# A change to a kernel

A Trainium2 kernel in raw Bass. Each change is traced through the code before it is run; then its result is given, and at the end why.

## The inputs

From the reference program:

~~~python
kernel_name = 'mk_xattn_ffn_d4_seqx_r4_e07c26'
~~~

The reference program's inputs, by name, type and shape:

~~~text
x: float32 [2, 1024, 256]
ctx_1024: float32 [2, 77, 256]
mask_BxSxS2_bk1: bool [2, 1024, 77]
mask_BxS2_bk0: bool [2, 77]
L0_xattn_Wq: float32 [16, 16, 64]
L0_xattn_bq: float32 [16, 64]
L0_xattn_Wk: float32 [16, 16, 64]
L0_xattn_bk: float32 [16, 64]
L0_xattn_Wv: float32 [16, 16, 64]
L0_xattn_bv: float32 [16, 64]
L0_xattn_Wo: float32 [256, 1024]
L0_xattn_bo: float32 [256]
L0_ffn_router_w: float32 [64, 256]
L0_ffn_w_gate: float32 [64, 256, 192]
L0_ffn_w_up: float32 [64, 256, 192]
L0_ffn_w_down: float32 [64, 192, 256]
L0_ffn_ws_gate_up: float32 [256, 384]
L0_ffn_ws_down: float32 [192, 256]
L1_xattn_Wq: float32 [256, 256]
L1_xattn_bq: float32 [256]
L1_xattn_Wk: float32 [256, 256]
L1_xattn_bk: float32 [256]
L1_xattn_Wv: float32 [256, 256]
L1_xattn_bv: float32 [256]
L1_xattn_Wo: float32 [256, 256]
L1_xattn_bo: float32 [256]
L1_ffn_wqkv: float32 [2, 256, 1536]
L1_ffn_q_scale: float32 [2, 64]
L1_ffn_k_scale: float32 [2, 64]
L1_ffn_wo: float32 [2, 512, 256]
L1_ffn_ln_g: float32 [2, 256]
L1_ffn_ln_b: float32 [2, 256]
L1_ffn_w1: float32 [2, 256, 1364]
L1_ffn_b1: float32 [2, 1364]
L1_ffn_w2: float32 [2, 682, 256]
L1_ffn_b2: float32 [2, 256]
L2_xattn_Wq: float32 [256, 256]
L2_xattn_bq: float32 [256]
L2_xattn_Wk: float32 [256, 256]
L2_xattn_bk: float32 [256]
L2_xattn_Wv: float32 [256, 256]
L2_xattn_bv: float32 [256]
L2_xattn_Wo: float32 [256, 256]
L2_xattn_bo: float32 [256]
L2_ffn_Wg: float32 [256, 8]
L2_ffn_W1: float32 [8, 256, 1024]
L2_ffn_b1: float32 [8, 1024]
L2_ffn_W2: float32 [8, 1024, 256]
L2_ffn_b2: float32 [8, 256]
L3_xattn_Wq: float32 [256, 1024]
L3_xattn_Wkv: float32 [256, 2048]
L3_xattn_Wo: float32 [1024, 256]
L3_xattn_bo: float32 [256]
L3_ffn_Wg: float32 [256, 8]
L3_ffn_bg: float32 [8]
L3_ffn_W1: float32 [8, 256, 1024]
L3_ffn_b1: float32 [8, 1024]
L3_ffn_W2: float32 [8, 1024, 256]
L3_ffn_b2: float32 [8, 256]
~~~

## The kernel

This version passes the check below. Parts that the changes do not touch are left out, as marked.

~~~python
from contextlib import ExitStack
import numpy as np
import concourse.bass as bass
from concourse import mybir
F32 = mybir.dt.float32
BF16 = mybir.dt.bfloat16
U8 = mybir.dt.uint8
U32 = mybir.dt.uint32
I32 = mybir.dt.int32
ALU = mybir.AluOpType
ACT = mybir.ActivationFunctionType
AX = mybir.AxisListType.X
P = 128
B, S, D = 2, 1024, 256
T = B * S // P
# ... lines 16 to 34 left out
def pipeline(eng, n, *phases, peel=0):
    lead = max(lag for lag, _ in phases) + peel
    lead += lead % 2
    def step(s, u):
        for lag, body in phases:
            if not isinstance(s, int) or 0 <= s - lag < n:
                body(s - lag, (u - lag) % 2)
    for s in range(lead):
        step(s, s % 2)
    pairs = max(n - lead, 0) // 2
    if pairs:
        with eng.Fori(0, pairs, 1) as i:
            for u in range(2):
                step(i * 2 + (lead + u), u)
    for s in range(lead + 2 * pairs, n + max(lag for lag, _ in phases)):
        step(s, s % 2)
# ... lines 51 to 313 left out
def load_x(nc, k, block, after=None):
# ... lines 315 to 319 left out
def attention(nc, k, a, d):
# ... lines 321 to 324 left out
    with ExitStack() as ctx:
# ... lines 326 to 346 left out
        score_ps = [s.bank(f"score{g}") for g in range(3)]
# ... lines 348 to 378 left out
        with nc.Block() as block:
# ... lines 380 to 382 left out
            def _(sp):
# ... lines 384 to 392 left out
                if a.mask == "tokens":
# ... lines 394 to 398 left out
                    pipeline(sp, T, (0, load))
# ... lines 400 to 402 left out
            def _(dve):
# ... lines 404 to 433 left out
                def maxima(t, u):
# ... lines 435 to 454 left out
                    def done(name):
                        dve.wait_ge(renormed.sem, renormed.at(t, name))
                    dve.wait_ge(added.sem, added.at(t, "stats"))
                    stand_alone(dve, dve_waited)
                    nc.vector.tensor_copy(st6[u][:, :], row(k.stats, t)).then_inc(renormed.sem, 1)
                    done("copy")
                    stand_alone(dve, dve_waited)
                    nc.vector.bn_aggr(mv[u][:, :], st6[u][:, :]).then_inc(renormed.sem, 1)
                    done("aggr")
                    stand_alone(dve, dve_waited)
                    nc.vector.tensor_copy(col(k.mean, t), mv[u][:, 0:1]).then_inc(renormed.sem, 1)
                    nc.vector.tensor_scalar(col(k.var, t), mv[u][:, 1:2], LN_EPS, None, ALU.add).then_inc(renormed.sem, 1)
                def renorm(t, u):
                    dve.wait_ge(powered.sem, powered.at(t, "powered"))
                    dve.wait_ge(returned.sem, returned.at(t - 2, "returned"))
                    nc.vector.tensor_scalar(xm[u][:, :], row(k.x, t), col(k.mean, t), col(k.rstd, t),
                                            ALU.subtract, ALU.mult).then_inc(renormed.sem, 1)
                def log(t, u):
                    e = ahead.m.e
                    if isinstance(t, int) and t == 0:
                        dve.wait_ge(ahead.router_in, 16 * ahead.router_n)
                    dve.wait_ge(routed.sem, routed.at(t, "routed"))
                    if ahead.m.cap is None:
                        nc.vector.tensor_tensor(row(ahead.logits, t), out_ps[:, D:D + e], ahead.bias[:, :], ALU.add).then_inc(logged.sem, 1)
                    else:
                        stand_alone(dve, dve_waited)
                        nc.vector.tensor_copy(row(ahead.logits, t), out_ps[:, D:D + e]).then_inc(logged.sem, 1)
                masks = [(2, mask_scores if a.mask == "tokens" else mask_keys)] if a.mask else []
                if ahead:
                    for st in (renormed, logged):
                        dve.sem_inc(st.sem, 2 * st.n)
                    pipeline(dve, T, (0, norm), (7, log), (5, renorm), *masks, (2, maxima), (4, restat), (3, add), (2, scale))
                else:
                    pipeline(dve, T, (0, norm), *masks, (2, maxima), (2, scale), (3, add))
            if ahead:
                @block.gpsimd
                def _(pool):
                    pool.sem_inc(powered.sem, 2)
                    def power(t, u):
                        pool.wait_ge(renormed.sem, renormed.at(t, "eps"))
                        nc.gpsimd.tensor_tensor(col(k.rstd, t), col(k.var, t), k.minus_half[:, 0:1], ALU.pow).then_inc(powered.sem, 1)
                    pipeline(pool, T, (0, power))
            @block.scalar
            def _(act):
                for st in (copied, exped, p_copied):
                    act.sem_inc(st.sem, 2 * st.n)
                def copy_x(t, u):
                    act.wait_ge(turned.sem, turned.at(t, "turned"))
                    act.wait_ge(scored.sem, scored.at(t - 2, scored.names[-1]))
                    nc.scalar.copy(xn_t[u][:, :, :], turned_ps[:, 0:D].rearrange("p (c n) -> p c n", c=DC)).then_inc(copied.sem, 1)
                def exp(t, u):
                    act.wait_ge(p_turned.sem, p_turned.at(t - 2, p_turned.names[-1]))
                    for g, (h0, h1) in enumerate(a.groups):
                        act.wait_ge(maxed.sem, maxed.at(t, f"g{g}"))
                        for h in range(h0, h1):
                            last = nc.scalar.activation(probs[u][:, h * J:(h + 1) * J], score_ps[g][:, (h - h0) * J:(h - h0 + 1) * J], ACT.Exp,
                                                        bias=mx[u][:, h:h + 1], accum_out=total[u][:, h:h + 1])
                        last.then_inc(exped.sem, 1)
                def copy_p(t, u):
                    for q, cs in enumerate(quads):
                        act.wait_ge(p_turned.sem, p_turned.at(t, f"q{q}"))
                        if q == 0:
                            act.wait_ge(mixed.sem, mixed.at(t - 2, "mixed"))
                        whole = [c for c in cs if a.chunks[c][1] == P]
                        last = None
                        if whole:
                            last = nc.scalar.copy(probs_t[u][:, whole[0]:whole[-1] + 1, :],
                                                  pt_ps[q][:, 0:len(whole) * P].rearrange("p (c n) -> p c n", n=P))
                        for c in cs:
                            if a.chunks[c][1] < P:
                                n = a.chunks[c][1]
                                last = nc.scalar.copy(probs_t[u][0:n, c, :], pt_ps[q][0:n, (c - cs[0]) * P:(c - cs[0] + 1) * P])
                        last.then_inc(p_copied.sem, 1)
                def recopy(t, u):
                    act.wait_ge(returned.sem, returned.at(t, "returned"))
                    act.wait_ge(routed.sem, routed.at(t - 2, "routed"))
                    x_t = turned_ps[:, 0:D].rearrange("p (c n) -> p c n", c=DC)
                    if ahead.m is M0:
                        nc.scalar.copy(ahead.xn_t[:, :, bass.ts(t, P)], x_t)
# ... lines 534 to 540 stand in the diff
            def _(pe):
                for st in (turned, scored, p_turned, mixed):
                    pe.sem_inc(st.sem, 2 * st.n)
                def turn(t, u):
                    pe.wait_ge(normed.sem, normed.at(t, "normed"))
                    pe.wait_ge(copied.sem, copied.at(t - 1, "copied"))
                    if ahead and (not isinstance(t, int) or t >= 6):
                        pe.wait_ge(recopied.sem, recopied.at(t - 6, "recopied"))
                    for c in range(DC):
                        last = nc.tensor.transpose(turned_ps[:, c * P:(c + 1) * P], xn[u][:, c * P:(c + 1) * P], k.ident[:, :])
                    last.then_inc(turned.sem, 1)
                def return_x(t, u):
                    pe.wait_ge(renormed.sem, renormed.at(t, "xm"))
                    pe.wait_ge(copied.sem, last_but(copied, t, 5, "copied"))
                    pe.wait_ge(recopied.sem, recopied.at(t - 1, "recopied"))
                    for c in range(DC):
                        last = nc.tensor.transpose(turned_ps[:, c * P:(c + 1) * P], xm[u][:, c * P:(c + 1) * P], k.ident[:, :])
                    last.then_inc(returned.sem, 1)
                def route_x(t, u):
                    if isinstance(t, int) and t == 0:
                        pe.wait_ge(ahead.router_in, 16 * ahead.router_n)
                    pe.wait_ge(recopied.sem, recopied.at(t, "recopied"))
                    pe.wait_ge(added.sem, last_but(added, t, 3, "x"))
                    pe.wait_ge(logged.sem, logged.at(t - 1, "logged"))
                    for c in range(DC):
                        last = nc.tensor.matmul(out_ps[:, D:D + ahead.m.e], xm_t[u][:, c, :], ahead.wr[:, c, :], start=c == 0, stop=c == DC - 1)
                    last.then_inc(routed.sem, 1)
                def score(t, u):
                    pe.wait_ge(copied.sem, copied.at(t, "copied"))
                    b = t // TB
                    if isinstance(t, int) and t == 0:
                        pe.wait_ge(c3_in, 16)
                        if not first:
                            pe.wait_ge(fold_in, 16)
                    for g, (h0, h1) in enumerate(a.groups):
                        width = (h1 - h0) * J
                        pe.wait_ge(exped.sem, exped.at(t - 1, f"g{g}"))
                        nc.tensor.matmul(score_ps[g][:, 0:width], k.ones3[:, :], c3[:, bass.ds(b * a.hj + h0 * J, width)],
                                         start=True, stop=False, skip_group_check=True)
                        for c in range(DC):
                            hs = [h for h in range(h0, h1) if c in a.blocks[h]]
                            if hs:
                                last = nc.tensor.matmul(score_ps[g][:, (hs[0] - h0) * J:(hs[-1] + 1 - h0) * J].rearrange("p (h j) -> p h j", j=J),
                                                        xn_t[u][:, c, :], fold[:, hs[0]:hs[-1] + 1, bass.ds(b, 1), c, :].rearrange("p h o j -> p h (o j)"),
                                                        start=False, stop=True, skip_group_check=True)
                        last.then_inc(scored.sem, 1)
                def turn_p(t, u):
                    pe.wait_ge(scaled.sem, scaled.at(t, "probs"))
                    for q, cs in enumerate(quads):
                        pe.wait_ge(p_copied.sem, p_copied.at(t - 1, f"q{q}"))
                        for c in cs:
                            c0, n = a.chunks[c]
                            last = nc.tensor.transpose(pt_ps[q][0:n, (c - cs[0]) * P:(c - cs[0] + 1) * P],
                                                       probs[u][:, c0:c0 + n], k.ident[:, :])
                        last.then_inc(p_turned.sem, 1)
                def mix(t, u):
                    b = t // TB
                    if isinstance(t, int) and t == 0:
                        pe.wait_ge(vw_in, 16 * nch)
                    pe.wait_ge(added.sem, added.at(t - 1, "x"))
                    if ahead and (not isinstance(t, int) or t >= 4):
                        pe.wait_ge(logged.sem, logged.at(t - 4, "logged"))
                    nc.tensor.matmul(out_ps[:, 0:D], k.ones3[:, :], c3[:, B * a.hj:], start=True, stop=False)
                    for q, cs in enumerate(quads):
                        pe.wait_ge(p_copied.sem, p_copied.at(t, f"q{q}"))
                        for c in cs:
                            n = a.chunks[c][1]
                            last = nc.tensor.matmul(out_ps[:, 0:D], probs_t[u][0:n, c, :],
                                                    vw[0:n, bass.ds(b, 1), c, :].rearrange("p o n -> p (o n)"),
                                                    start=False, stop=c == nch - 1)
                    last.then_inc(mixed.sem, 1)
# ... lines 612 to 618 stand in the diff
    def __init__(self, name, e, top, hidden, cap, tile, ntiles, act, group):
        self.name, self.e, self.top, self.hidden, self.cap, self.tile = name, e, top, hidden, cap, tile
        self.stride = ntiles // e * tile
        self.ntiles, self.act, self.group = ntiles, act, group
        self.rows = ntiles * tile
M0 = Experts("m0", 64, 8, 192, 128, P, 64, ACT.Silu, 4)
M2 = Experts("m2", 8, 2, 1024, 538, 108, 40, ACT.Gelu_apprx_tanh, 8)
M3 = Experts("m3", 8, 2, 1024, None, P, 2 * T + 8, ACT.Gelu, 8)
NOWHERE = 100000.0
TOP_EPS = 1e-12
def route(nc, k, m, d, r):
    shared = m is M0
    E, K, G = m.e, m.top, m.group
    groups = T // G
    F = m.hidden
    HC, HP = 2, F // 2
    N = G * P
    with ExitStack() as ctx:
        s = Scope(k, ctx, m.name + "r")
        lg, pr = r.ahead.logits, s.sb("pr", [P, G, E])
        mx, tot, inv = s.sb("mx", [P, G]), s.sb("tot", [P, G]), s.sb("inv", [P, G])
        top, idx, idxf = s.sb("top", [P, G, 8]), s.sb("idx", [P, G, 8], U32), s.sb("idxf", [P, G, K])
        onehot, picked = s.sb("onehot", [P, G, K, E]), s.sb("picked", [P, G, K, E])
        mask, cum = s.pair("mask", [P, G, E]), s.pair("cum", [P, G + 1, E])
        pos, over, kept, slotf = (s.sb(n, [P, G, K]) for n in ("pos", "over", "kept", "slotf"))
        tsum, tmax, tinv, wk = s.sb("tsum", [P, G]), s.sb("tmax", [P, G]), s.sb("tinv", [P, G]), s.sb("wk", [P, G, K])
        y_ps, pos_ps = [s.bank("y0"), s.bank("y1")], s.bank("pos")
        gu_ps = s.bank("gu", 2048)
        if shared:
            wgu, wd = s.sb("wgu", [P, DC, 2 * F]), s.sb("wd", [HP, HC, D])
            gate, h_t = s.sb("gate", [HP, HC, N]), s.pair("ht", [HP, HC, N])
        if m.cap is not None:
            xs, slot = s.pair("xs", [P, G, D]), s.pair("slot", [P, G, K], U32)
        loaded, cleared, waited, pool_waited = s.sem("loaded"), s.sem("cleared"), s.sem("waited"), s.sem("poolwaited")
        scattered = s.lasting_sems("scattered")
        nload = 2 * shared
        shifted, exped = s.steps("shifted", "max", "sub"), s.steps("exped")
        ranked = s.steps("ranked", "sum", "inv", "prob", "top", "idx", "idxf", "onehot", "mask", *(f"cum{j}" for j in range(G)))
        counted = s.steps("counted")
        placed = s.steps("placed", "picked", "pos", "tsum", "tmax", "tinv", "wk", "kept", "over", "slotf", "slot", "rows", "slots", "weights")
        gu_made, gated, hidden, y_made, added = (s.steps(n) for n in ("gumade", "gated", "hidden", "ymade", "added"))
        def per_e(ap):
            return ap.rearrange("p g k -> p (g k)").unsqueeze(2).broadcast_to([P, G * K, E])
        with nc.Block() as block:
            @block.sync
            def _(sp):
                for n0, n1 in r.old_runs:
                    sp.sem_clear(range(n0, n1))
                if shared:
                    sp.dma_start(wgu[:, :, :], d["sgu"].rearrange("(c p) f -> p c f", p=P)).then_inc(loaded, 16)
                    sp.dma_start(wd[:, :, :], d["sd"].rearrange("(c p) f -> p c f", p=HP)).then_inc(loaded, 16)
                if m is not M0:
                    for e in range(E):
                        sp.dma_start(r.w2[:, e, :, :], d["w2"][e].rearrange("(c p) f -> p c f", p=P)).then_inc(r.w_in, 16)
            @block.gpsimd
            def _(pool):
                if m.cap is None:
                    return
                pool.wait_ge(r.zeroed, 16 * r.nzero)
                def scatter(c, u):
                    pool.wait_ge(placed.sem, placed.at(c, "rows"))
                    stand_alone(pool, pool_waited)
                    for j in range(G):
                        for i in range(K):
                            nc.gpsimd.indirect_dma_start(r.xbuf[:, :], bass.IndirectOffsetOnAxis(slot[u][:, j, i:i + 1], 0), xs[u][:, j, :], None,
                                                         bounds_check=m.rows - 1, oob_is_err=False).then_inc(scattered[u], 16)
                pipeline(pool, groups, (0, scatter))
                for u in range(2):
                    pool.wait_ge(scattered[u], 16 * G * K * (groups // 2))
            @block.vector
            def _(dve):
                for st in (shifted, ranked, placed, hidden, added):
                    dve.sem_inc(st.sem, 2 * st.n)
                nc.vector.memset(cum[0][:, 0, :], 0.0).then_inc(cleared, 1)
                dve.wait_ge(cleared, 1)
                def rank(c, u):
                    def done(name):
                        dve.wait_ge(ranked.sem, ranked.at(c, name))
                    lgc = lg[:, bass.ts(c, G), :]
# ... lines 698 to 778 left out
                if shared:
                    pipeline(dve, groups, (0, rank), (0, place), (1, hide), (1, add), peel=2)
                else:
                    pipeline(dve, groups, (0, rank), (0, place), peel=2)
                dve.wait_ge(placed.sem, placed.at(groups - 1, "weights"))
            @block.scalar
            def _(act):
                for st in (exped, gated):
                    act.sem_inc(st.sem, 2 * st.n)
                def exp(c, u):
# ... lines 789 to 795 left out
                pipeline(act, groups, *([(0, exp)] + [(0, silu)] * shared))
            @block.tensor
            def _(pe):
# ... lines 799 to 823 left out
                if shared:
                    pipeline(pe, groups, (0, count), (0, gate_up), (1, down))
                else:
                    pipeline(pe, groups, (0, count))
# ... lines 828 to 833 left out
def lay_out_slots(nc, k, m, r, pos_ps, scattered):
    E, K = m.e, m.top
    with ExitStack() as ctx:
# ... lines 837 to 845 left out
        with nc.Block() as block:
            @block.vector
            def _(dve):
# ... lines 849 to 881 left out
                pipeline(dve, T, (0, prepare), peel=2)
            @block.gpsimd
            def _(pool):
# ... lines 885 to 892 left out
                pipeline(pool, T, (0, scatter))
                for u in range(2):
                    pool.wait_ge(scattered[u], 16 * K * (T // 2))
def narrow_experts(nc, k, m, d, r):
# ... lines 897 to 899 left out
    with ExitStack() as ctx:
# ... lines 901 to 911 left out
        with nc.Block() as block:
            @block.sync
            def _(sp):
# ... lines 915 to 925 left out
                pipeline(sp, npair, (0, load_x), (1, load_w))
            @block.gpsimd
            def _(pool):
# ... lines 929 to 931 left out
                pipeline(pool, npair, (0, store))
# ... lines 933 to 935 left out
            def _(pe):
                for st in (turned, gu_made, y_made):
                    pe.sem_inc(st.sem, 2 * st.n)
                def turn(q, u):
# ... lines 940 to 966 left out
                pipeline(pe, npair, (0, turn), (3, down), (1, gate_up))
            @block.scalar
            def _(act):
                for st in (gated, copied):
                    act.sem_inc(st.sem, 2 * st.n)
                def copy_x(q, u):
# ... lines 973 to 980 left out
                pipeline(act, npair, (0, copy_x), (1, silu))
            @block.vector
            def _(dve):
# ... lines 984 to 994 left out
                pipeline(dve, npair, (3, copy_y), (1, hide), peel=2)
def wide_experts(nc, k, m, d, r):
    HC, R = m.hidden // P, m.tile
    with ExitStack() as ctx:
# ... lines 999 to 1012 left out
        with nc.Block() as block:
            @block.sync
            def _(sp):
# ... lines 1016 to 1024 left out
                pipeline(sp, m.ntiles, (0, load), (3, store))
# ... lines 1026 to 1028 left out
            def _(pe):
# ... lines 1030 to 1033 left out
                def turn(t, u):
# ... lines 1035 to 1059 left out
                pipeline(pe, m.ntiles, (0, turn), (1, up), (2, down))
            @block.scalar
            def _(act):
# ... lines 1063 to 1073 left out
                pipeline(act, m.ntiles, (0, activate))
            @block.vector
            def _(dve):
# ... lines 1077 to 1079 left out
                def copy_x(t, u):
# ... lines 1081 to 1093 left out
                pipeline(dve, m.ntiles, (0, copy_w1), (0, copy_x), (3, add_b2))
def combine(nc, k, m, r, jobs):
    K = m.top
    G = 8 // K
    with ExitStack() as ctx:
# ... lines 1099 to 1105 left out
        with nc.Block() as block:
            @block.gpsimd
            def _(pool):
# ... lines 1109 to 1118 left out
                pipeline(pool, T // G, (0, gather))
            @block.vector
            def _(dve):
# ... lines 1122 to 1142 left out
                pipeline(dve, T // G, (0, index), (1, add), peel=2)
            if m is M3:
# ... lines 1145 to 1148 left out
                def _(sp):
# ... lines 1150 to 1152 left out
                    pipeline(sp, T // G, (0, store))
# ... lines 1154 to 1164 left out
        r.iota, r.before, r.ones = k.iota, k.before, k.ones
# ... lines 1166 to 1194 left out
    here, before = t + (t // TB + 1), t + t // TB
# ... lines 1196 to 1198 left out
def local_attention(nc, k, d, l, y_in, y_out, lo):
    with ExitStack() as ctx:
# ... lines 1201 to 1212 left out
        score_ps = [s.bank(f"score{j}") for j in range(4)]
# ... lines 1214 to 1227 left out
        nload = 4 + 4
        with nc.Block() as block:
            @block.sync
            def _(sp):
                for i, n in enumerate(("cosq", "sinq", "cosk", "sink")):
                    sp.dma_start(tables[i][:, :, :], d[n].rearrange("(w p) e -> p w e", p=P)).then_inc(loaded, 16)
                for i, n in enumerate(("qs", "qs_turned", "ks", "ks_turned")):
                    sp.dma_start(scales[:, i, :], d[n][l].partition_broadcast(P)).then_inc(loaded, 16)
                for u in range(2):
                    sp.sem_inc(h_in[u], 16)
                def load(t, u):
                    sp.wait_ge(turned.sem, turned.at(t - 2, "turned"))
                    y_shift(sp, h[u], y_in, t, h_in[u])
                    if isinstance(t, int) and t == 0:
                        lo.load_forward(sp, l)
                pipeline(sp, T, (0, load), peel=2)
            @block.gpsimd
            def _(pool):
                pool.sem_inc(powered.sem, 2)
                pool.wait_ge(ready, 2)
                def power(t, u):
                    pool.wait_ge(roped.sem, roped.at(t, "clamp"))
                    nc.gpsimd.tensor_tensor(inv_norm[u][:, :], clamped[u][:, :], k.minus_half[:, :], ALU.pow).then_inc(powered.sem, 1)
                pipeline(pool, T, (0, power))
            @block.vector
            def _(dve):
                for st in (roped, maxed, o_scaled, added):
                    dve.sem_inc(st.sem, 2 * st.n)
                nc.vector.memset(k_t[1][:, :, :], 0.0).then_inc(ready, 1)
                nc.vector.memset(v[1][:, :], 0.0).then_inc(ready, 1)
                dve.wait_ge(loaded, 16 * nload)
                for i in range(4):
                    nc.vector.tensor_tensor(tables[i][:, :, :], tables[i][:, :, :],
                                            scales[:, i, :].unsqueeze(1).broadcast_to([P, TB, LD]), ALU.mult).then_inc(ready, 1)
                dve.wait_ge(ready, 6)
                def table(i, t, half=None):
                    e0, e1 = (0, LD) if half is None else (half * 32, half * 32 + 32)
                    return tables[i][:, bass.ts(t % TB, 1), e0:e1].broadcast_to([P, LH, e1 - e0])
                def rope(t, u):
                    def done(name):
                        dve.wait_ge(roped.sem, roped.at(t, name))
                    for i, n in enumerate("qk"):
                        dve.wait_ge(squared.sem, squared.at(t, n))
                        nc.vector.tensor_reduce(ss[u][:, i * LH:(i + 1) * LH], squares[u][:, i, :].rearrange("p (h e) -> p h e", h=LH),
                                                AX, ALU.add).then_inc(roped.sem, 1)
                    done("ssk")
                    nc.vector.tensor_scalar(clamped[u][:, :], ss[u][:, :], NORM_EPS2, None, ALU.max).then_inc(roped.sem, 1)
                    for i, (n, ps) in enumerate((("q", q_ps), ("k", k_ps))):
                        src = ps[:, :].rearrange("p (h e) -> p h e", h=LH)
                        nc.vector.tensor_tensor(cosed[:, i, :, :], src, table(2 * i, t), ALU.mult).then_inc(roped.sem, 1)
                        for half in range(2):
                            nc.vector.tensor_tensor(sined[:, i, :, half * 32:half * 32 + 32], src[:, :, 32 - half * 32:64 - half * 32],
                                                    table(2 * i + 1, t, half), ALU.mult).then_inc(roped.sem, 1)
                        done(f"{n}sin1")
                        if i == 0:
                            dve.wait_ge(qk_turned.sem, qk_turned.at(t - 2, "k"))
                        nc.vector.tensor_tensor(qk[u][:, i, :].rearrange("p (h e) -> p h e", h=LH), cosed[:, i, :, :], sined[:, i, :, :],
                                                ALU.add).then_inc(roped.sem, 1)
                    done("k")
                    dve.wait_ge(powered.sem, powered.at(t, "powered"))
                    keys = qk[u][:, 1, :].rearrange("p (h e) -> p h e", h=LH)
                    nc.vector.tensor_tensor(keys, keys, inv_norm[u][:, LH:2 * LH].unsqueeze(2).broadcast_to([P, LH, LD]),
                                            ALU.mult).then_inc(roped.sem, 1)
                def maxima(t, u):
                    dve.wait_ge(exped.sem, exped.at(t - 2, "3"))
                    for j, (h0, h1) in enumerate(SCORE_BANKS):
                        dve.wait_ge(scored.sem, scored.at(t, f"{j}"))
                        nc.vector.tensor_reduce(mx[u][:, h0:h1 + 1:2], score_ps[j][:, :].rearrange("p (h e) -> p h e", h=2), AX, ALU.max).then_inc(maxed.sem, 1)
                        dve.wait_ge(maxed.sem, maxed.at(t, f"max{j}"))
                        nc.vector.scalar_tensor_tensor(nb[u][:, h0:h1 + 1:2], mx[u][:, h0:h1 + 1:2], -1.0, inv_norm[u][:, h0:h1 + 1:2],
                                                       ALU.mult, ALU.mult).then_inc(maxed.sem, 1)
                def scale_o(t, u):
                    dve.wait_ge(exped.sem, exped.at(t, "3"))
                    nc.vector.reciprocal(inv[u][:, :], total[u][:, :]).then_inc(o_scaled.sem, 1)
                    dve.wait_ge(o_scaled.sem, o_scaled.at(t, "inv"))
                    dve.wait_ge(mixed.sem, mixed.at(t, "mixed"))
                    dve.wait_ge(o_turned.sem, o_turned.at(t - 2, "oturned"))
                    nc.vector.tensor_tensor(o[u][:, :].rearrange("p (h e) -> p h e", h=LH), c_ps[:, :].rearrange("p (h e) -> p h e", h=LH),
                                            inv[u][:, :].unsqueeze(2).broadcast_to([P, LH, LD]), ALU.mult).then_inc(o_scaled.sem, 1)
# ... lines 1307 to 1313 stand in the diff
                    act.sem_inc(st.sem, 2 * st.n)
                def copy_h(t, u):
                    act.wait_ge(turned.sem, turned.at(t, "turned"))
                    act.wait_ge(projected.sem, projected.at(t - 2, "v"))
                    nc.scalar.copy(h_t[u][:, :, :], c_ps[:, 0:D].rearrange("p (c n) -> p c n", c=DC)).then_inc(copied.sem, 1)
                def copy_o(t, u):
                    act.wait_ge(o_turned.sem, o_turned.at(t, "oturned"))
                    act.wait_ge(made.sem, made.at(t - 2, "made"))
                    nc.scalar.copy(o_t[u][:, :, :], v_ps[:, :].rearrange("p (c n) -> p c n", c=4)).then_inc(o_copied.sem, 1)
                def copy_qk(t, u):
                    act.wait_ge(qk_turned.sem, qk_turned.at(t, "q"))
                    act.wait_ge(scored.sem, scored.at(t - 1, "3"))
                    nc.scalar.copy(q_t[u][:, :, :], q_ps[:, :].rearrange("p (c n) -> p c n", c=4)).then_inc(qk_copied.sem, 1)
                    act.wait_ge(qk_turned.sem, qk_turned.at(t, "k"))
                    nc.scalar.copy(k_t[u][:, :, :], k_ps[:, :].rearrange("p (c n) -> p c n", c=4)).then_inc(qk_copied.sem, 1)
                def exp(t, u):
                    act.wait_ge(p_turned.sem, p_turned.at(t - 2, "3"))
                    act.wait_ge(o_scaled.sem, o_scaled.at(t - 2, "inv"))
                    for j, pair in enumerate(SCORE_BANKS):
                        act.wait_ge(maxed.sem, maxed.at(t, f"bias{j}"))
                        for i, hh in enumerate(pair):
                            last = nc.scalar.activation(probs[u][:, hh, :], score_ps[j][:, i * 2 * P:(i + 1) * 2 * P], ACT.Exp,
                                                        bias=nb[u][:, hh:hh + 1], scale=inv_norm[u][:, hh:hh + 1],
                                                        accum_out=total[u][:, hh:hh + 1])
                        last.then_inc(exped.sem, 1)
                def square(t, u):
                    for i, (n, ps) in enumerate((("q", q_ps), ("k", k_ps))):
                        act.wait_ge(projected.sem, projected.at(t, n))
                        act.wait_ge(roped.sem, roped.at(t - 2, "ssk"))
                        nc.scalar.activation(squares[u][:, i, :], ps[:, :], ACT.Square).then_inc(squared.sem, 1)
                def copy_p(t, u):
                    act.wait_ge(mixed.sem, mixed.at(t - 2, "mixed"))
                    for j, (h0, h1) in enumerate(SCORE_BANKS):
                        act.wait_ge(p_turned.sem, p_turned.at(t, f"{j}"))
                        nc.scalar.copy(probs_t[u][:, h0:h1 + 1:2, :, :].rearrange("p h w n -> p h (w n)"),
                                       score_ps[j][:, :].rearrange("p (h n) -> p h n", h=2)).then_inc(p_copied.sem, 1)
                def copy_v(t, u):
                    act.wait_ge(projected.sem, projected.at(t, "v"))
                    act.wait_ge(mixed.sem, mixed.at(t - 1, "mixed"))
                    nc.scalar.copy(v[u][:, :], v_ps[:, :]).then_inc(v_copied.sem, 1)
                pipeline(act, T, (1, copy_qk), (2, copy_o), (0, copy_h), (1, exp), (0, square), (1, copy_p), (0, copy_v))
            @block.tensor
            def _(pe):
                for st in (turned, projected, qk_turned, scored, p_turned, mixed, o_turned, made):
                    pe.sem_inc(st.sem, 2 * st.n)
                pe.wait_ge(lo.attention_in[l], 32)
                pe.wait_ge(ready, 2)
                def turn(t, u):
                    pe.wait_ge(h_in[u], (t - u) * 24 + 64)
                    pe.wait_ge(o_scaled.sem, o_scaled.at(t - 2, "o"))
                    for c in range(DC):
                        last = nc.tensor.transpose(c_ps[:, c * P:(c + 1) * P], h[u][:, c * P:(c + 1) * P], k.ident[:, :])
                    last.then_inc(turned.sem, 1)
                def project(t, u):
                    pe.wait_ge(copied.sem, copied.at(t, "copied"))
                    for i, ps in enumerate((q_ps, k_ps, v_ps)):
                        if i < 2:
                            pe.wait_ge(qk_copied.sem, qk_copied.at(t - 1, "qk"[i]))
                        else:
                            pe.wait_ge(added.sem, added.at(t - 2, "added"))
                        for c in range(DC):
                            last = nc.tensor.matmul(ps[:, :], h_t[u][:, c, :], wqkv[:, c, i * INNER:(i + 1) * INNER],
                                                    start=c == 0, stop=c == DC - 1)
                        last.then_inc(projected.sem, 1)
                def turn_qk(t, u):
                    pe.wait_ge(roped.sem, roped.at(t, "k"))
                    for i, ps in enumerate((q_ps, k_ps)):
                        if i == 1:
                            pe.wait_ge(roped.sem, roped.at(t, "knorm"))
                        for c in range(4):
                            last = nc.tensor.transpose(ps[:, c * P:(c + 1) * P], qk[u][:, i, c * P:(c + 1) * P], k.ident[:, :])
                        last.then_inc(qk_turned.sem, 1)
                def score(t, u):
                    pe.wait_ge(qk_copied.sem, qk_copied.at(t, "k"))
                    first = 1 - (t % TB + (TB - 1)) // TB
                    for j in range(4):
                        pe.wait_ge(p_copied.sem, p_copied.at(t - 1, f"{j}"))
                        nc.tensor.matmul(score_ps[j][:, :], lo.ident16[:, :], lo.shut[:, bass.ts(first, 1), :].rearrange("p o n -> p (o n)"),
                                         start=True, stop=False, skip_group_check=True)
                    for j0 in (0, 2):
                        for i in range(2):
                            for j in (j0, j0 + 1):
                                hh = SCORE_BANKS[j][i]
                                p0 = LD * (hh % 2)
                                for w, kt in enumerate((k_t[1 - u], k_t[u])):
                                    c0 = i * 2 * P + w * P
                                    last = nc.tensor.matmul(score_ps[j][:, c0:c0 + P], q_t[u][p0:p0 + LD, hh // 2, :], kt[p0:p0 + LD, hh // 2, :],
                                                            start=False, stop=True, skip_group_check=True)
                                if i == 1:
                                    last.then_inc(scored.sem, 1)
                def turn_p(t, u):
                    for j, pair in enumerate(SCORE_BANKS):
                        pe.wait_ge(exped.sem, exped.at(t, f"{j}"))
                        for i, hh in enumerate(pair):
                            for w in range(2):
                                c0 = i * 2 * P + w * P
                                last = nc.tensor.transpose(score_ps[j][:, c0:c0 + P], probs[u][:, hh, w * P:(w + 1) * P], k.ident[:, :])
                        last.then_inc(p_turned.sem, 1)
                def mix(t, u):
                    pe.wait_ge(v_copied.sem, v_copied.at(t, "vcopied"))
                    pe.wait_ge(copied.sem, copied.at(t + 1, "copied") if not isinstance(t, int) or t + 1 < T else copied.at(t, "copied"))
                    for j, pair in enumerate(SCORE_BANKS):
                        pe.wait_ge(p_copied.sem, p_copied.at(t, f"{j}"))
                        for hh in pair:
                            for w, vw in enumerate((v[1 - u], v[u])):
                                last = nc.tensor.matmul(c_ps[:, hh * LD:(hh + 1) * LD], probs_t[u][:, hh, w, :], vw[:, hh * LD:(hh + 1) * LD],
                                                        start=w == 0, stop=w == 1)
                    last.then_inc(mixed.sem, 1)
                def turn_o(t, u):
                    pe.wait_ge(o_scaled.sem, o_scaled.at(t, "o"))
                    pe.wait_ge(v_copied.sem, v_copied.at(t + 1, "vcopied") if not isinstance(t, int) or t + 1 < T else v_copied.at(t, "vcopied"))
                    for c in range(4):
                        last = nc.tensor.transpose(v_ps[:, c * P:(c + 1) * P], o[u][:, c * P:(c + 1) * P], k.ident[:, :])
                    last.then_inc(o_turned.sem, 1)
                def output(t, u):
                    pe.wait_ge(o_copied.sem, o_copied.at(t, "ocopied"))
# ... lines 1430 to 1436 stand in the diff
        nch = len(HID_CHUNKS)
        nb = nch // 2
        w1g = s.sb("w1g", [P, DC, 2 * HID])
        w1, w2, gain, offset, b1 = lo.w1, lo.w2, lo.gain, lo.offset, lo.b1
        bias = s.sb("bias", [P, 2 * nch])
        rest, rest2 = s.sb("rest", [1, D]), s.sb("rest2", [1, D])
        b2 = [s.sb(f"b2part{i}", [1, D], BF16) for i in range(3)]
        ones = s.sb("ones", [1, P], BF16)
        h, z, z_t = s.pair("h", [P, D]), s.pair("z", [P, D]), s.pair("zt", [P, DC, P])
        st6, mv, ve, rstd = s.pair("st", [P, 6]), s.pair("mv", [P, 2]), s.pair("ve", [P, 1]), s.pair("rstd", [P, 1])
        gelu, hid_t = s.pair("gelu", [P, nch, P]), s.pair("hidt", [P, nch, P])
        banks = [[s.bank(f"m{u}{i}") for i in range(nb)] for u in range(2)]
        t_ps, y_ps = s.bank("t"), s.bank("y")
        folded, biased, split, h_in, dve_waited = s.sem("folded"), s.sem("biased"), s.sem("split"), s.sems("hin"), s.sem("dvewaited")
        normed = s.steps("normed", "stats", "aggr", "eps", "z")
        powered, turned, copied = s.steps("powered"), s.steps("turned"), s.steps("copied")
        made, gated, hidden = (s.steps(n, *"012") for n in ("made", "gated", "hidden"))
        y_made, added = s.steps("ymade"), s.steps("added", *(["y"] if l == 0 else ["y", "x", "stats"]))
        def column(c, half):
            c0, n = HID_CHUNKS[c]
            return half * HID + c0, n
        with nc.Block() as block:
            @block.sync
            def _(sp):
                for u in range(2):
                    sp.sem_inc(h_in[u], 16)
                def load(t, u):
                    sp.wait_ge(normed.sem, normed.at(t - 2, "z"))
                    y_shift(sp, h[u], y_in, t, h_in[u])
                    if isinstance(t, int) and t == 0 and l == 0:
                        lo.load_attention(sp, 1)
                pipeline(sp, T, (0, load), peel=2)
            @block.gpsimd
            def _(pool):
                pool.sem_inc(powered.sem, 2)
                def power(t, u):
                    pool.wait_ge(normed.sem, normed.at(t, "eps"))
                    nc.gpsimd.tensor_tensor(rstd[u][:, :], ve[u][:, :], k.minus_half[:, 0:1], ALU.pow).then_inc(powered.sem, 1)
                pipeline(pool, T, (0, power))
            @block.vector
            def _(dve):
                for st in (normed, hidden, added):
                    dve.sem_inc(st.sem, 2 * st.n)
                dve.wait_ge(lo.forward_in[l], 16 * lo.forward_n)
                nc.vector.memset(bias[:, :], 0.0).then_inc(folded, 1)
                nc.vector.memset(ones[:, :], 1.0).then_inc(folded, 1)
                for c in range(DC):
                    nc.vector.tensor_scalar(w1g[:, c, :], w1[:, c, :], gain[:, c:c + 1], None, ALU.mult).then_inc(folded, 1)
                dve.wait_ge(folded, 2)
                dve.wait_ge(biased, 1)
                for half in range(2):
                    c0, n = nch * half, HID_CHUNKS[-1][1]
                    nc.vector.tensor_tensor(bias[:, c0:c0 + nch - 1], b1[:, c0:c0 + nch - 1], y_ps[:, c0:c0 + nch - 1], ALU.add).then_inc(folded, 1)
                    nc.vector.tensor_tensor(bias[0:n, c0 + nch - 1:c0 + nch], b1[0:n, c0 + nch - 1:c0 + nch],
                                            y_ps[0:n, c0 + nch - 1:c0 + nch], ALU.add).then_inc(folded, 1)
                nc.vector.tensor_copy(b2[0][:, :], lo.b2[:, :]).then_inc(split, 1)
                dve.wait_ge(split, 1)
                nc.vector.tensor_tensor(rest[:, :], lo.b2[:, :], b2[0][:, :], ALU.subtract).then_inc(split, 1)
                dve.wait_ge(split, 2)
                nc.vector.tensor_copy(b2[1][:, :], rest[:, :]).then_inc(split, 1)
                dve.wait_ge(split, 3)
                nc.vector.tensor_tensor(rest2[:, :], rest[:, :], b2[1][:, :], ALU.subtract).then_inc(split, 1)
                dve.wait_ge(split, 4)
                nc.vector.tensor_copy(b2[2][:, :], rest2[:, :]).then_inc(split, 1)
                dve.wait_ge(folded, 8)
                def stats(t, u):
                    def done(name):
                        dve.wait_ge(normed.sem, normed.at(t, name))
                    dve.wait_ge(h_in[u], (t - u) * 24 + 64)
                    nc.vector.bn_stats(st6[u][:, :], h[u][:, :]).then_inc(normed.sem, 1)
                    done("stats")
                    stand_alone(dve, dve_waited)
                    nc.vector.bn_aggr(mv[u][:, :], st6[u][:, :]).then_inc(normed.sem, 1)
                    done("aggr")
                    nc.vector.tensor_scalar(ve[u][:, :], mv[u][:, 1:2], LN_EPS, None, ALU.add).then_inc(normed.sem, 1)
                def norm(t, u):
                    dve.wait_ge(powered.sem, powered.at(t, "powered"))
                    dve.wait_ge(turned.sem, turned.at(t - 2, "turned"))
                    nc.vector.tensor_scalar(z[u][:, :], h[u][:, :], mv[u][:, 0:1], rstd[u][:, 0:1], ALU.subtract, ALU.mult).then_inc(normed.sem, 1)
# ... lines 1516 to 1533 left out
                pipeline(dve, T, (0, stats), (0, norm), (4, add), (2, hide))
            @block.scalar
            def _(act):
# ... lines 1537 to 1553 left out
                pipeline(act, T, (0, copy_z), (1, gate))
            @block.tensor
            def _(pe):
# ... lines 1557 to 1568 left out
                def turn(t, u):
# ... lines 1570 to 1593 left out
                pipeline(pe, T, (0, turn), (3, down), (1, up))
# ... lines 1595 to 1655 left out
    before, here = np.where(i > j, SHUT, 0.0), np.where(i < j, SHUT, 0.0)
# ... lines 1657 to 1674 left out
        k.iota, k.before, k.ones = s.sb("iota", [P, 64]), s.sb("before", [P, P]), s.sb("ones", [P, P])
# ... lines 1676 to 1801 left out
~~~

## The check

Each version is built for the chip and then run in the instruction-level simulator with its race detector on. The run must end, and the outputs must be finite and agree with the reference within bounds. A version can fail by a data race, a semaphore race, a deadlock, NaN or inf, wrong values, a read of memory that it has not written, or a refusal by the build. The simulator fills memory that was never written with NaN and refuses most reads of bytes that still belong to an earlier tile. The race detector takes semaphore waits and drains, with what follows from them, as order. Queue order serves between TensorE's matmuls and transposes, except in the row-tile case below; on another engine it does not order a compute instruction's write after an earlier compute instruction's read, whatever the distance. It also counts as data races, when nothing orders them, two engines on one PSUM bank and 32-partition quadrant, reads included; two matmuls from different row tiles of one tiling mode into one bank and quadrant; and two Pool instructions in which different Q7 cores both read or both write the same 16 partitions, the cores being counted from each operand's start partition. A wait on an engine's compute instruction covers its earlier compute instructions. Most reads of SBUF or PSUM bytes last written under another tensor's name are refused, padding included.

## Change 1, to the kernel above

~~~diff
--- before.py
+++ after.py
@@ -534,7 +534,7 @@
                     nc.scalar.copy(xm_t[u][:, :, :], x_t).then_inc(recopied.sem, 1)
                 if ahead:
                     act.sem_inc(recopied.sem, 2)
-                    pipeline(act, T, (3, copy_p), (2, exp), (0, copy_x), (5, recopy))
+                    pipeline(act, T, (3, copy_p), (0, copy_x), (2, exp), (5, recopy))
                 else:
                     pipeline(act, T, (3, copy_p), (2, exp), (0, copy_x))
             @block.tensor
@@ -612,7 +612,7 @@
                 if ahead:
                     for st in (returned, routed):
                         pe.sem_inc(st.sem, 2 * st.n)
-                    pipeline(pe, T, (3, turn_p), (3, mix), (1, score), (0, turn), (5, return_x), (6, route_x))
+                    pipeline(pe, T, (3, turn_p), (0, turn), (3, mix), (1, score), (5, return_x), (6, route_x))
                 else:
                     pipeline(pe, T, (3, turn_p), (3, mix), (1, score), (0, turn))
 class Experts:
@@ -1307,7 +1307,7 @@
                 def add(t, u):
                     dve.wait_ge(made.sem, made.at(t, "made"))
                     nc.vector.tensor_tensor(y_row(y_out, t), y_row(y_in, t), v_ps[:, 0:D], ALU.add).then_inc(added.sem, 1)
-                pipeline(dve, T, (2, add), (1, maxima), (0, rope), (1, scale_o))
+                pipeline(dve, T, (1, maxima), (2, add), (0, rope), (1, scale_o))
             @block.scalar
             def _(act):
                 for st in (copied, squared, qk_copied, v_copied, exped, p_copied, o_copied):
@@ -1430,7 +1430,7 @@
                     for c in range(4):
                         last = nc.tensor.matmul(v_ps[:, 0:D], o_t[u][:, c, :], wo[:, c, :], start=c == 0, stop=c == 3)
                     last.then_inc(made.sem, 1)
-                pipeline(pe, T, (1, turn_qk), (2, turn_o), (0, turn), (2, output), (1, score), (0, project), (1, turn_p), (1, mix))
+                pipeline(pe, T, (1, turn_qk), (2, turn_o), (0, turn), (1, score), (2, output), (0, project), (1, turn_p), (1, mix))
 def local_feed_forward(nc, k, d, l, y_in, y_out, lo):
     with ExitStack() as ctx:
         s = Scope(k, ctx, f"lf{l}")
~~~

### Trace

1. The hunks, in order.
 - Hunk 1, `attention`, ScalarE, `ahead` branch: `copy_x` (lag 0) moves ahead of `exp` (lag 2). Touches `turned_ps`, `xn_t`, `probs`, `total`, `score_ps`, `copied`, `exped`.
 - Hunk 2, `attention`, TensorE, `ahead` branch: `turn` (lag 0) moves ahead of `mix` and `score`. Touches `turned_ps`, `out_ps`, `turned`, `mixed`, `scored`.
 - Hunk 3, `local_attention`, VectorE: `maxima` (lag 1) moves ahead of `add` (lag 2). Touches `score_ps`, `mx`, `nb`, `v_ps`, `maxed`, `added`.
 - Hunk 4, `local_attention`, TensorE: `score` (lag 1) moves ahead of `output` (lag 2). Touches `score_ps`, `v_ps`, `scored`, `made`.
 No count, shape or wait value changes.

2. Hunks 1 and 2: is there a cycle at middle step s=10? TensorE runs turn_p(7), turn(10), mix(7), score(9), return_x(5), route_x(4). ScalarE runs copy_p(7), copy_x(10), exp(8), recopy(5). VectorE runs norm(10), log(3), renorm(5), in a0 mask_scores(8), maxima(8), restat(6), add(7), scale(8). turn(10) waits normed(10), copied(9), recopied(4); the last two come from ScalarE step 9. norm(10) opens VectorE step 10, and turn_p(7) already needs scaled(7), the end of VectorE step 9. copy_x(10) waits turned(10) and scored(8), the latter from TensorE step 9. exp(8) waits maxed(8), which needs scored(8). mix(7) waits added(6) from VectorE step 9, logged(3) from log(3), whose routed(3) is TensorE step 9, and p_copied(7), first on ScalarE. Everything points backward, so there is no cycle on the printed waits. The body of `norm` is left out.

3. Can turn(10) overwrite `turned_ps` too early, having lost the waits of `mix` and `score` in front of it? Its readers are copy_x(9), closed by `copied.at(t - 1, "copied")`, and recopy(4), closed by `recopied.at(t - 6, "recopied")`. return_x(5) then waits copied(10) through `last_but(copied, t, 5, "copied")`. For t below 6 the skipped wait matters only if return_x ran earlier; return_x(0) is at step 5 after turn(5), and turn(6) waits recopied(0).

4. Did copy_x lean on turned(s) covering score(s-1)? It writes `xn_t[u]`, last read by score(s-2), and `scored.at(t - 2, scored.names[-1])` names exactly that. score(9) uses the other half.

5. Did anyone lean on copied(s) covering exp(s-2)? score(10) overwrites `score_ps` and waits `exped.at(t - 1, f"g{g}")`, which is later than exp(8). exp(8) writes `total[0]` after scale(6), because maxed(8) follows scale(6) on VectorE. mx of parity 0 is overwritten by maxima(8) after scored(8), whose score waited exped(7), covering exp(6). `probs` has `p_turned.at(t - 2, ...)`.

6. `out_ps` is one bank shared by mix and route_x. mix(7) waits added(6) and logged(3); route_x(4) waits added(7) and logged(3). mix's start and accumulating matmuls remain contiguous on TensorE, so no other start clears that bank's bits in between.

7. Hunks 3 and 4: cycle at s=5? TensorE: turn_qk(4), turn_o(3), turn(5), score(4), output(3), project(5), turn_p(4), mix(4). score(4) waits qk_copied(4) and p_copied(3); copy_qk(4) is first on ScalarE and copy_p(3) is step 4. maxima(4) waits scored(4) and exped(2). output(3) waits o_copied(3), which precedes exp on ScalarE. add(3) waits made(3). project(5) waits added(3), and both its forerunners, maxima(4) and add(3), need only TensorE work placed earlier. rope(5) follows squared(5). The two moves agree.

8. `v_ps`: project(5) overwrites what add(3) reads, closed by `added.at(t - 2, "added")`. The tail has no project(16): turn_o(15) at step 17 writes `v_ps` after add(14) of step 16. Which wait? `o_scaled.at(t, "o")`: scale_o(15) still follows add(14) on VectorE, and a wait on it covers earlier VectorE instructions.

9. `score_ps` in hunk 4: score(4) follows copy_p(3) by `p_copied.at(t - 1, ...)`; maxima and exp of tile 3 precede that copy. `q_t` and `k_t` come through qk_copied(4). maxima(4) rewrites `nb[0]` after exped(2), and inv_norm(4) was awaited in rope(4), one step earlier. First trips: score(0) and maxima(0) at step 1 meet no add or output; at step 2 the order of step 7 holds.

10. Semaphore increments still come from the same engine in the same tile order, so no wait can be met by a different count. The riskiest access is turn_o(15) writing `v_ps` after add(14), closed by `pe.wait_ge(o_scaled.sem, o_scaled.at(t, "o"))`; next is the early turn, closed by its copied and recopied waits. The forecast is a pass.

Verdict before the run: it passes the check (chance of passing: 94 in 100).

### Result

The version passed the check.

## Why change 1 passed

A near version deadlocked:

~~~text
DeadlockException: Deadlock detected!
simulate(): machine quiescent with 30 timeline(s) still parked — deadlock:
  core 0 I-1298: parked on SemWait { wait: SyncWait { sync_type: semaphore, id: 134, ant_name: Some("a0_turned"), wait_mode: sem_ge_imm, wait_value: Some(5), wait_reg: None }, receive_overhead_ns: 4 }
  core 0 I-1668: parked on SemWait { wait: SyncWait { sync_type: semaphore, id: 139, ant_name: Some("a0_exped"), wait_mode: sem_ge_imm, wait_value: Some(7), wait_reg: None }, receive_overhead_ns: 29 }
[cut]
~~~

From that version to this one:

~~~diff
--- before.py
+++ after.py
@@ -535,5 +535,5 @@
                 if ahead:
                     act.sem_inc(recopied.sem, 2)
-                    pipeline(act, T, (3, copy_p), (0, copy_x), (5, recopy), (2, exp))
+                    pipeline(act, T, (3, copy_p), (0, copy_x), (2, exp), (5, recopy))
                 else:
                     pipeline(act, T, (3, copy_p), (2, exp), (0, copy_x))
@@ -613,5 +613,5 @@
                     for st in (returned, routed):
                         pe.sem_inc(st.sem, 2 * st.n)
-                    pipeline(pe, T, (3, turn_p), (3, mix), (1, score), (0, turn), (5, return_x), (6, route_x))
+                    pipeline(pe, T, (3, turn_p), (0, turn), (3, mix), (1, score), (5, return_x), (6, route_x))
                 else:
                     pipeline(pe, T, (3, turn_p), (3, mix), (1, score), (0, turn))
@@ -1308,5 +1308,5 @@
                     dve.wait_ge(made.sem, made.at(t, "made"))
                     nc.vector.tensor_tensor(y_row(y_out, t), y_row(y_in, t), v_ps[:, 0:D], ALU.add).then_inc(added.sem, 1)
-                pipeline(dve, T, (2, add), (1, maxima), (0, rope), (1, scale_o))
+                pipeline(dve, T, (1, maxima), (2, add), (0, rope), (1, scale_o))
             @block.scalar
             def _(act):
@@ -1431,5 +1431,5 @@
                         last = nc.tensor.matmul(v_ps[:, 0:D], o_t[u][:, c, :], wo[:, c, :], start=c == 0, stop=c == 3)
                     last.then_inc(made.sem, 1)
-                pipeline(pe, T, (1, turn_qk), (2, turn_o), (0, turn), (2, output), (1, score), (0, project), (1, turn_p), (1, mix))
+                pipeline(pe, T, (1, turn_qk), (2, turn_o), (0, turn), (1, score), (2, output), (0, project), (1, turn_p), (1, mix))
 def local_feed_forward(nc, k, d, l, y_in, y_out, lo):
     with ExitStack() as ctx:
~~~

The place most likely to break is a cycle between TensorE and ScalarE in `attention`.

`score` waits `exped.at(t - 1, f"g{g}")`. In trip s that is exp(s-2), which ScalarE now runs after copy_x(s). copy_x(s) waits `turned.at(t, "turned")`. TensorE's `(0, turn)` now stands before `(1, score)`, so turn(s) does not stand behind that score and nothing closes.

The near version also ran `copy_x` before `exp` on ScalarE, with `recopy` between them, but kept `turn` behind `score` on TensorE. At s=2, copy_x(2) waits `a0_turned` for 5 (2 seeded plus 3). turn(2) stands behind score(1), which waits `a0_exped` for 7 (6 seeded for three groups, plus one). exp(0) stands behind copy_x(2). The message shows both values parked.

The `(2, exp), (5, recopy)` order matters too. With `recopy` first, recopy(0) in trip 5 would wait return_x(0), behind score(4), which needs exp(3), behind that recopy (not run).

The rule comes from the code: each engine issues in order, so a wait blocks whatever its pipeline places later. The original kernel was safe because `exp` stood before `copy_x`.

On a chip. No chip run of this version is shown, and a pass in the simulator leaves that open.

The trace in hindsight. Step 2 decided the case: turn(10) precedes score(9), and its listed waits are acyclic. It left out two edges of the real risk: score(9) needs exped(8) in the same trip, and recopy(5) needs returned(5) from return_x(5), placed after score(9). Step 5 quoted the exped wait, but only for overwriting. Steps 7 and 8 recount correctly for the `local_attention` moves.

Step 2 rested on the left-out body of `norm`, steps 3 and 6 on the left-out `last_but`, and step 5 on the left-out `scale`. The result settles these doubts for the simulator only.

To carry over. When reordering phases of two engines' software pipelines, list every same-trip wait in both directions, and check that no producer stands behind a wait that needs its own consumer's later work.
